# A change to a kernel

A Trainium2 kernel in raw Bass. Each change is traced through the code before it is run; then its result is given, and at the end why.

## The reference

~~~python
import numpy as np
import jax
import jax.numpy as jnp
def _softmax(x, axis=-1):
    return jax.nn.softmax(x, axis=axis)
def _gelu(x):
    return jax.nn.gelu(x, approximate=True)
def _silu(x):
    return jax.nn.silu(x)
def _sigmoid(x):
    return jax.nn.sigmoid(x)
def _layernorm(x, axis=-1, eps=1e-05):
    m = jnp.mean(x, axis=axis, keepdims=True)
    v = jnp.var(x, axis=axis, keepdims=True)
    return (x - m) / jnp.sqrt(v + eps)
def _scatter_add(tgt, idx, src, axis=0):
    return tgt.at[idx].add(src)
def _segment_sum(src, seg, n):
    return jax.ops.segment_sum(src, seg, n)
kernel_name = 'mk_rec_standalone_d1_rec_r8_c248be'
def setup_inputs(seed: int=0):
    np.random.seed(seed)
    _w = jnp.asarray
    def _rec_inputs():
        import jax
        import jax.numpy as jnp
        _rk = jax.random.key(seed)
        r_feature = -0.0002422 + 0.999987 * jax.random.normal(jax.random.fold_in(_rk, 1), (512, 200, 64), jnp.float32)
        return r_feature
    r_feature = _rec_inputs()
    def _L0_rec_setup():
        import jax, jax.numpy as jnp
        import numpy as np
        B, F, E = (256, 200, 64)
        key = jax.random.key(seed)
        k1, k2 = jax.random.split(key)
        feature = jax.random.normal(k1, (B, F, E), dtype=jnp.float32)
        weight = 0.01 * jax.random.normal(k2, (F, E, E), dtype=jnp.float32)
        return {'feature': feature, 'weight': weight}
    _L0_rec_all = _L0_rec_setup()
    _L0_rec_in = {k: v for k, v in _L0_rec_all.items() if k in ('weight',)}
    del _L0_rec_all
    return {'r_feature': r_feature, 'L0_rec_weight': _L0_rec_in['weight']}
def reference(r_feature, L0_rec_weight):
    import jax
    import jax.numpy as jnp
    def _L0_rec_ref(feature, weight):
        import jax, jax.numpy as jnp
        import numpy as np
        B, F, E = (256, 200, 64)
        bilinear = jnp.einsum('bie,ied->bid', feature, weight)
        out = jnp.einsum('bid,bjd->bij', bilinear, feature)
        return out
    y = _L0_rec_ref(r_feature, L0_rec_weight)
    return y
_drawn_inputs = setup_inputs
def setup_inputs(seed=0):
    import zlib
    import numpy as np
    out = dict(_drawn_inputs(seed))
    spreads = {}
    factors = {}
    for name, (base, spread) in spreads.items():
        noise = np.random.default_rng([zlib.crc32(name.encode()), seed]).standard_normal(out[name].shape)
        drawn = base * np.exp(spread * noise) if base else spread * noise
        out[name] = jnp.asarray(drawn.astype(out[name].dtype))
    for name, factor in factors.items():
        out[name] = (out[name] * factor).astype(out[name].dtype)
    return out
~~~

## The kernel

This version passes the check below.

~~~python
import concourse.bass as bass
from concourse import mybir
F32 = mybir.dt.float32
BATCH, FIELDS, EMB = 512, 200, 64
GROUPS = 4
HALVES = 2
QUADS = BATCH // GROUPS // 4
SLOTS_PER_HALF = 2 * QUADS
TOP, MID, TAIL = 128, 64, 8
TAIL_TILE = 32
LOW_ROWS, TOP_ROWS = range(TOP, FIELDS), range(0, TOP)
BANK = 512
BANK_PAIRS = 4
BANK_FIELDS = BANK // SLOTS_PER_HALF
MIX_UNIT = 2 * BANK_FIELDS
MIX_UNITS = {"low": -(-len(LOW_ROWS) // MIX_UNIT), "top": len(TOP_ROWS) // MIX_UNIT}
UNITS = {"mid": QUADS // 2, "tail": QUADS // 4, "top": QUADS}
SLOTS = 4
ROUNDS = {part: units // 2 // SLOTS for part, units in UNITS.items()}
DMAS = {"mid": 1, "tail": 4, "top": 1}
PARTS = ("mid", "tail", "top")
MIXES = sum(MIX_UNITS.values())
SCORES = sum(UNITS.values())
ENGINE_SCORES = SCORES // 2
SLOT_OUTS = 16 * sum(ROUNDS[p] * DMAS[p] for p in PARTS)
FREE = 1
W_PIECES = ((TOP, FIELDS), (0, TOP))
X_PIECES = 8
PIECE_QUADS = QUADS // X_PIECES
X_LOADS = 16 * X_PIECES
def scores_before(part):
    return sum(UNITS[p] for p in PARTS[:PARTS.index(part)])
def outs_before(part):
    return 16 * sum(ROUNDS[p] * DMAS[p] for p in PARTS[:PARTS.index(part)])
def mix_units(chunk):
    rows = LOW_ROWS if chunk == "low" else TOP_ROWS
    for u in range(MIX_UNITS[chunk]):
        first = rows[0] + u * MIX_UNIT
        yield u, first, min(MIX_UNIT, rows[-1] + 1 - first)
def engine_mixes(chunk, engine, before=None):
    units = MIX_UNITS[chunk] if before is None else before
    return sum(u % 2 == engine for u in range(units))
def group_mixes(engine):
    return engine_mixes("low", engine) + engine_mixes("top", engine)
def half_rows(h):
    return slice(h * EMB, (h + 1) * EMB)
def build(nc, x, weight, out_top, out_mid, out_tail):
    sb = lambda name, shape: nc.alloc_sbuf_tensor(name, shape, F32)
    w_sb = sb("w_sb", [128, FIELDS, EMB])
    x_sb = sb("x_sb", [128, 2, QUADS, FIELDS, 2])
    mixed = sb("mixed", [128, QUADS, TOP, 2])
    tile = sb("tile", [128, SLOTS, 2, HALVES, 2, FIELDS])
    psum = nc.alloc_psum_tensor("psum", [128, 2 * BANK_PAIRS, BANK], F32)
    sem = nc.alloc_semaphore
    w_loaded = [sem(f"w_loaded{n}") for n in range(len(W_PIECES))]
    x_loaded = sem("x_loaded")
    mix_ready = sem("mix_ready")
    score_ready = sem("score_ready")
    mix_copied = [sem("mix_act"), sem("mix_dve")]
    score_copied = [sem("score_act"), sem("score_dve")]
    slot_out = [sem(f"slot_out{s}") for s in range(SLOTS)]
    with nc.Block() as block:
        @block.sync
        def _(sp):
            def load_x(g, piece):
                a = piece * PIECE_QUADS
                sp.dma_start(x_sb[:, g % 2, a:a + PIECE_QUADS], x[g, :, a:a + PIECE_QUADS]).then_inc(x_loaded, 16)
            def load_w(n):
                a, b = W_PIECES[n]
                sp.dma_start(w_sb[:, a:b, :], weight[:, a:b, :]).then_inc(w_loaded[n], 16)
            def write_tile(g, part, t):
                s = t % SLOTS
                done = FREE + g * ENGINE_SCORES + scores_before(part) // 2 + t + 1
                sp.wait_ge(score_copied[0], done)
                sp.wait_ge(score_copied[1], done)
                if part == "tail":
                    for c in range(4):
                        last = TAIL_TILE * (c + 1)
                        sp.dma_start(out_tail[g, t, c], tile[last - TAIL:last, s]).then_inc(slot_out[s], 16)
                else:
                    out = out_top if part == "top" else out_mid
                    sp.dma_start(out[g, t], tile[:, s]).then_inc(slot_out[s], 16)
            for piece in range(X_PIECES):
                load_x(0, piece)
            for n in range(len(W_PIECES)):
                load_w(n)
            for g in range(GROUPS):
                written = 0
                for part in PARTS:
                    for t in range(UNITS[part] // 2):
                        write_tile(g, part, t)
                        written += 1
                        if written % 3 == 0 and written // 3 <= X_PIECES and g + 1 < GROUPS:
                            load_x(g + 1, written // 3 - 1)
            for s in range(SLOTS):
                sp.wait_ge(slot_out[s], GROUPS * SLOT_OUTS)
        @block.tensor
        def _(pe):
            def mix(g, buf, chunk):
                pe.wait_ge(w_loaded[0 if chunk == "low" else 1], 16)
                for u, first, fields in mix_units(chunk):
                    if u < BANK_PAIRS:
                        before = g * ENGINE_SCORES + (0 if chunk == "low" else scores_before("top") // 2)
                        pe.wait_ge(score_copied[u % 2], FREE + before)
                    else:
                        engine = u % 2
                        before = engine_mixes("low", engine) if chunk == "top" else 0
                        before += engine_mixes(chunk, engine, u - BANK_PAIRS + 1)
                        pe.wait_ge(mix_copied[engine], g * group_mixes(engine) + before)
                    for n in range(fields):
                        bank, r = u % BANK_PAIRS * 2 + n // BANK_FIELDS, n % BANK_FIELDS
                        for h in range(HALVES):
                            last = nc.tensor.matmul(
                                psum[half_rows(h), bank, r * SLOTS_PER_HALF:(r + 1) * SLOTS_PER_HALF],
                                w_sb[half_rows(h), first + n, :], x_sb[half_rows(h), buf, :, first + n, :],
                                start=True, stop=True)
                    last.then_inc(mix_ready, 1)
            def score(g, buf, part, matmuls):
                chunk = "top" if part == "top" else "low"
                for engine in range(2):
                    done = engine_mixes("low", engine) + (engine_mixes("top", engine) if chunk == "top" else 0)
                    pe.wait_ge(mix_copied[engine], g * group_mixes(engine) + done)
                for u in range(UNITS[part]):
                    if part == "tail" or u >= BANK_PAIRS:
                        done = (scores_before(part) + u - BANK_PAIRS) // 2 + 1
                        pe.wait_ge(score_copied[u % 2], FREE + g * ENGINE_SCORES + done)
                    for partition, piece, rows, quad, pair in matmuls(u):
                        for h in range(HALVES):
                            last = nc.tensor.matmul(
                                psum[partition:partition + len(rows), u % BANK_PAIRS * 2 + h,
                                     piece * FIELDS:(piece + 1) * FIELDS],
                                mixed[half_rows(h), quad, rows[0]:rows[-1] + 1, pair],
                                x_sb[half_rows(h), buf, quad, :, pair],
                                start=True, stop=True)
                    last.then_inc(score_ready, 1)
            def mid_matmuls(u):
                return [(pair * MID, a, range(MID), 2 * u + a, pair) for a in range(2) for pair in range(2)]
            def tail_matmuls(u):
                rows = range(MID + TAIL - TAIL_TILE, MID + TAIL)
                return [((2 * q + pair) * TAIL_TILE, a, rows, 4 * u + 2 * a + q, pair)
                        for a in range(2) for q in range(2) for pair in range(2)]
            def top_matmuls(u):
                return [(0, pair, range(TOP), u, pair) for pair in range(2)]
            for g in range(GROUPS):
                buf = g % 2
                pe.wait_ge(x_loaded, (g + 1) * X_LOADS)
                mix(g, buf, "low")
                score(g, buf, "mid", mid_matmuls)
                score(g, buf, "tail", tail_matmuls)
                mix(g, buf, "top")
                score(g, buf, "top", top_matmuls)
        def copies(eng, copy, engine):
            def copy_mix(g, chunk):
                for u, first, fields in mix_units(chunk):
                    if u % 2 != engine:
                        continue
                    ready = g * MIXES + (MIX_UNITS["low"] if chunk == "top" else 0) + u + 1
                    eng.wait_ge(mix_ready, ready)
                    bank = u % BANK_PAIRS * 2
                    i = first - (TOP if chunk == "low" else 0)
                    source = psum[:, bank:bank + 2, :].rearrange(
                        "p b (r q s) -> p q (b r) s", r=BANK_FIELDS, q=QUADS)
                    copy(mixed[:, :, i:i + fields, :], source[:, :, 0:fields, :]).then_inc(mix_copied[engine], 1)
            def copy_scores(g, part, k, slots_used=True):
                for s in range(SLOTS):
                    u = 2 * s + engine
                    ready = g * SCORES + scores_before(part) + k * (2 * SLOTS) + u + 1
                    eng.wait_ge(score_ready, ready)
                    if slots_used:
                        out = g * SLOT_OUTS + outs_before(part) + k * (16 * DMAS[part])
                        eng.wait_ge(slot_out[s], out)
                    bank = u % BANK_PAIRS * 2
                    copy(tile[:, s, engine].rearrange("p h a j -> p h (a j)"),
                         psum[:, bank:bank + 2, 0:2 * FIELDS]).then_inc(score_copied[engine], 1)
            def copy_rounds(g, part, first=0):
                with eng.Fori(first, ROUNDS[part]) as k:
                    copy_scores(g, part, k)
            def copy_rest(g):
                copy_scores(g, "tail", 0)
                copy_mix(g, "top")
                copy_rounds(g, "top")
            eng.sem_inc(score_copied[engine], FREE)
            copy_mix(0, "low")
            copy_scores(0, "mid", 0, slots_used=False)
            copy_rounds(0, "mid", first=1)
            copy_rest(0)
            with eng.Fori(1, GROUPS) as g:
                copy_mix(g, "low")
                copy_rounds(g, "mid")
                copy_rest(g)
        @block.scalar
        def _(act):
            copies(act, nc.scalar.copy, 0)
        @block.vector
        def _(dve):
            copies(dve, nc.vector.tensor_copy, 1)
def kernel(r_feature, L0_rec_weight):
    import numpy as np
    import concourse.bacc as bacc
    from concourse.bass_utils import run_bass_kernel_spmd
    x = np.asarray(r_feature).reshape(GROUPS, HALVES, QUADS, 2, FIELDS, EMB)
    x = np.ascontiguousarray(x.transpose(0, 1, 5, 2, 4, 3)).reshape(GROUPS, HALVES * EMB, QUADS, FIELDS, 2)
    w = np.asarray(L0_rec_weight).transpose(1, 0, 2)
    w = np.ascontiguousarray(np.concatenate([w, w], axis=0))
    nc = bacc.Bacc("TRN2", target_bir_lowering=False, num_devices=1)
    shapes = {
        "top": (GROUPS, QUADS // 2, TOP, 2, HALVES, 2, FIELDS),
        "mid": (GROUPS, QUADS // 4, 2 * MID, 2, HALVES, 2, FIELDS),
        "tail": (GROUPS, QUADS // 8, 4, TAIL, 2, HALVES, 2, FIELDS),
    }
    args = [nc.dram_tensor("x_dram", x.shape, F32, kind="ExternalInput").ap(),
            nc.dram_tensor("w_dram", w.shape, F32, kind="ExternalInput").ap()]
    args += [nc.dram_tensor(f"out_{n}_dram", s, F32, kind="ExternalOutput").ap() for n, s in
             ((n, shapes[n]) for n in ("top", "mid", "tail"))]
    build(nc, *args)
    r = run_bass_kernel_spmd(nc, [{"x_dram": x, "w_dram": w}], core_ids=[0]).results[0]
    top = r["out_top_dram"].transpose(0, 4, 1, 3, 5, 2, 6).reshape(GROUPS, HALVES, QUADS, 2, TOP, FIELDS)
    mid = r["out_mid_dram"].reshape(GROUPS, QUADS // 4, 2, MID, 2, HALVES, 2, FIELDS)
    mid = mid.transpose(0, 5, 1, 4, 6, 2, 3, 7).reshape(GROUPS, HALVES, QUADS, 2, MID, FIELDS)
    tail = r["out_tail_dram"].reshape(GROUPS, QUADS // 8, 2, 2, TAIL, 2, HALVES, 2, FIELDS)
    tail = tail.transpose(0, 6, 1, 5, 7, 2, 3, 4, 8).reshape(GROUPS, HALVES, QUADS, 2, TAIL, FIELDS)
    return np.concatenate([top, mid, tail], axis=4).reshape(BATCH, FIELDS, FIELDS)
~~~

## The check

Each version is built for the chip and then run in the instruction-level simulator with its race detector on. The run must end, and the outputs must be finite and agree with the reference within bounds. A version can fail by a data race, a semaphore race, a deadlock, NaN or inf, wrong values, a read of memory that it has not written, or a refusal by the build. The simulator fills memory that was never written with NaN and refuses most reads of bytes that still belong to an earlier tile.

## Change 1, to the kernel above

~~~diff
--- before.py
+++ after.py
@@ -2,192 +2,246 @@
 from concourse import mybir
 F32 = mybir.dt.float32
 BATCH, FIELDS, EMB = 512, 200, 64
-GROUPS = 4
-HALVES = 2
-QUADS = BATCH // GROUPS // 4
-SLOTS_PER_HALF = 2 * QUADS
-TOP, MID, TAIL = 128, 64, 8
-TAIL_TILE = 32
-LOW_ROWS, TOP_ROWS = range(TOP, FIELDS), range(0, TOP)
+GROUPS, SLOTS = 8, 64
+MAIN, REST = 96, 8
+TOP = MAIN + REST
+PIECES = 3
+PIECE = MAIN // PIECES
+MIX = [(16 * m, 8, 2) for m in range(5)] + [(80, 4, 2), (88, 4, 2), (MAIN, 4, 1)]
+MIXES = len(MIX)
+MADE = FIELDS // 2
 BANK = 512
 BANK_PAIRS = 4
-BANK_FIELDS = BANK // SLOTS_PER_HALF
-MIX_UNIT = 2 * BANK_FIELDS
-MIX_UNITS = {"low": -(-len(LOW_ROWS) // MIX_UNIT), "top": len(TOP_ROWS) // MIX_UNIT}
-UNITS = {"mid": QUADS // 2, "tail": QUADS // 4, "top": QUADS}
-SLOTS = 4
-ROUNDS = {part: units // 2 // SLOTS for part, units in UNITS.items()}
-DMAS = {"mid": 1, "tail": 4, "top": 1}
-PARTS = ("mid", "tail", "top")
-MIXES = sum(MIX_UNITS.values())
-SCORES = sum(UNITS.values())
-ENGINE_SCORES = SCORES // 2
-SLOT_OUTS = 16 * sum(ROUNDS[p] * DMAS[p] for p in PARTS)
-FREE = 1
-W_PIECES = ((TOP, FIELDS), (0, TOP))
-X_PIECES = 8
-PIECE_QUADS = QUADS // X_PIECES
-X_LOADS = 16 * X_PIECES
-def scores_before(part):
-    return sum(UNITS[p] for p in PARTS[:PARTS.index(part)])
-def outs_before(part):
-    return 16 * sum(ROUNDS[p] * DMAS[p] for p in PARTS[:PARTS.index(part)])
-def mix_units(chunk):
-    rows = LOW_ROWS if chunk == "low" else TOP_ROWS
-    for u in range(MIX_UNITS[chunk]):
-        first = rows[0] + u * MIX_UNIT
-        yield u, first, min(MIX_UNIT, rows[-1] + 1 - first)
-def engine_mixes(chunk, engine, before=None):
-    units = MIX_UNITS[chunk] if before is None else before
-    return sum(u % 2 == engine for u in range(units))
-def group_mixes(engine):
-    return engine_mixes("low", engine) + engine_mixes("top", engine)
+UNIT_SAMPLES = 2
+SCORES = SLOTS // UNIT_SAMPLES
+MIX_AFTER = (7, 9, 12, 14, 17, 20, 22, 24)
+UNITS = SCORES + MIXES
+STEPS = 8
+STEP_SLOTS = SLOTS // STEPS
+STEP_UNITS = STEP_SLOTS // UNIT_SAMPLES
+NEXT_STEPS_AFTER = {28: 0, 30: 1}
+STEPS_AFTER = {STEP_UNITS * n + 2: n + 2 for n in range(STEPS - 2)}
+EXPANSIONS = 3
+TILE_UNITS = 2
+TILES = SCORES // TILE_UNITS
+TILE_SLOTS = 4
 def half_rows(h):
     return slice(h * EMB, (h + 1) * EMB)
-def build(nc, x, weight, out_top, out_mid, out_tail):
+def position(m):
+    return sum(width * banks for _, width, banks in MIX[:m])
+def engine_of(u):
+    return 0 if u % 2 == 0 or u % 8 == 7 else 1
+def fields_by_position():
+    made = [[], []]
+    for first, width, banks in MIX:
+        if first == MAIN:
+            for h in range(2):
+                made[h] += range(first + h * width, first + (h + 1) * width)
+        else:
+            for bank in range(banks):
+                for h in range(2):
+                    a = h * TOP + first + bank * width
+                    made[h ^ bank] += range(a, a + width)
+    return [made[h] + made[1 - h] for h in range(2)]
+def order(g):
+    for u in range(SCORES):
+        yield "score", g, u
+        if u in MIX_AFTER and g + 1 < GROUPS:
+            yield "mix", g + 1, MIX_AFTER.index(u)
+def count_copies():
+    copies, number = [], {}
+    units = [("mix", 0, m) for m in range(MIXES)] + [unit for g in range(GROUPS) for unit in order(g)]
+    a = d = 0
+    for n, (kind, g, k) in enumerate(units):
+        engine = 0 if kind == "mix" else engine_of(k)
+        a, d = a + (engine == 0), d + (engine == 1)
+        copies.append((a, d))
+        number[kind, g, k] = n
+    return copies, number
+COPIES, NUMBER = count_copies()
+STRIDE = [COPIES[MIXES - 1 + UNITS][e] - COPIES[MIXES - 1][e] for e in range(2)]
+def build(nc, x, x_rest, weight, weight_rest, out, out_rest):
     sb = lambda name, shape: nc.alloc_sbuf_tensor(name, shape, F32)
-    w_sb = sb("w_sb", [128, FIELDS, EMB])
-    x_sb = sb("x_sb", [128, 2, QUADS, FIELDS, 2])
-    mixed = sb("mixed", [128, QUADS, TOP, 2])
-    tile = sb("tile", [128, SLOTS, 2, HALVES, 2, FIELDS])
+    w_sb = sb("w_sb", [128, TOP, EMB])
+    x_in = sb("x_in", [128, TOP, SLOTS])
+    x_now = sb("x_now", [128, SLOTS, TOP])
+    made = sb("made", [128, 2, SLOTS, MADE])
+    mixed = sb("mixed", [128, SLOTS, FIELDS])
+    tile = sb("tile", [128, TILE_SLOTS, 2, TILE_UNITS, UNIT_SAMPLES * FIELDS])
     psum = nc.alloc_psum_tensor("psum", [128, 2 * BANK_PAIRS, BANK], F32)
     sem = nc.alloc_semaphore
-    w_loaded = [sem(f"w_loaded{n}") for n in range(len(W_PIECES))]
-    x_loaded = sem("x_loaded")
-    mix_ready = sem("mix_ready")
-    score_ready = sem("score_ready")
-    mix_copied = [sem("mix_act"), sem("mix_dve")]
-    score_copied = [sem("score_act"), sem("score_dve")]
-    slot_out = [sem(f"slot_out{s}") for s in range(SLOTS)]
+    zeroed = sem("zeroed")
+    w_loaded = [sem(f"w_loaded{p}") for p in range(PIECES + 1)]
+    x_loaded = [sem(f"x_loaded{p}") for p in range(PIECES + 1)]
+    x_placed = sem("x_placed")
+    mixed_placed = sem("mixed_placed")
+    unit_ready = sem("unit_ready")
+    copied = [sem("copied_act"), sem("copied_dve")]
+    slot_out = [sem(f"slot_out{s}") for s in range(TILE_SLOTS)]
+    def piece_of(m):
+        return MIX[m][0] // PIECE
     with nc.Block() as block:
         @block.sync
         def _(sp):
-            def load_x(g, piece):
-                a = piece * PIECE_QUADS
-                sp.dma_start(x_sb[:, g % 2, a:a + PIECE_QUADS], x[g, :, a:a + PIECE_QUADS]).then_inc(x_loaded, 16)
-            def load_w(n):
-                a, b = W_PIECES[n]
-                sp.dma_start(w_sb[:, a:b, :], weight[:, a:b, :]).then_inc(w_loaded[n], 16)
-            def write_tile(g, part, t):
-                s = t % SLOTS
-                done = FREE + g * ENGINE_SCORES + scores_before(part) // 2 + t + 1
-                sp.wait_ge(score_copied[0], done)
-                sp.wait_ge(score_copied[1], done)
-                if part == "tail":
-                    for c in range(4):
-                        last = TAIL_TILE * (c + 1)
-                        sp.dma_start(out_tail[g, t, c], tile[last - TAIL:last, s]).then_inc(slot_out[s], 16)
+            def load_x(g, p):
+                if p < PIECES:
+                    fields = slice(p * PIECE, (p + 1) * PIECE)
+                    sp.dma_start(x_in[:, fields, :], x[g, :, fields, :]).then_inc(x_loaded[p], 16)
                 else:
-                    out = out_top if part == "top" else out_mid
-                    sp.dma_start(out[g, t], tile[:, s]).then_inc(slot_out[s], 16)
-            for piece in range(X_PIECES):
-                load_x(0, piece)
-            for n in range(len(W_PIECES)):
-                load_w(n)
+                    sp.dma_start(x_in[half_rows(0), MAIN:TOP, :], x_rest[g]).then_inc(x_loaded[p], 16)
+            def load_w(p):
+                if p < PIECES:
+                    fields = slice(p * PIECE, (p + 1) * PIECE)
+                    sp.dma_start(w_sb[:, fields, :], weight[:, fields, :]).then_inc(w_loaded[p], 16)
+                else:
+                    sp.dma_start(w_sb[half_rows(0), MAIN:TOP, :], weight_rest[:]).then_inc(w_loaded[p], 16)
+            for p in range(PIECES + 1):
+                load_x(0, p)
+                load_w(p)
             for g in range(GROUPS):
-                written = 0
-                for part in PARTS:
-                    for t in range(UNITS[part] // 2):
-                        write_tile(g, part, t)
-                        written += 1
-                        if written % 3 == 0 and written // 3 <= X_PIECES and g + 1 < GROUPS:
-                            load_x(g + 1, written // 3 - 1)
-            for s in range(SLOTS):
-                sp.wait_ge(slot_out[s], GROUPS * SLOT_OUTS)
+                for t in range(TILES):
+                    k = g * TILES + t
+                    s = k % TILE_SLOTS
+                    for u in range(TILE_UNITS * t, TILE_UNITS * (t + 1)):
+                        e = engine_of(u)
+                        sp.wait_ge(copied[e], COPIES[NUMBER["score", g, u]][e])
+                    sp.dma_start(out[g, t], tile[0:MAIN, s]).then_inc(slot_out[s], 16)
+                    sp.dma_start(out_rest[g, t], tile[MAIN:TOP, s, 0]).then_inc(slot_out[s], 16)
+                    if g + 1 < GROUPS and t == (5 if g == 0 else 0):
+                        sp.wait_ge(x_placed, STEPS * (g + 1))
+                        sp.wait_ge(unit_ready, NUMBER["mix", g, MIXES - 1] + 1)
+                        for p in range(PIECES + 1):
+                            load_x(g + 1, p)
+            for s in range(TILE_SLOTS):
+                sp.wait_ge(slot_out[s], 32 * (GROUPS * TILES // TILE_SLOTS))
+        @block.gpsimd
+        def _(pool):
+            nc.gpsimd.memset(x_in[half_rows(1), MAIN:TOP, :], 0.0).then_inc(zeroed, 1)
+            pool.wait_ge(zeroed, 1)
+            for g in range(GROUPS):
+                for p in range(PIECES + 1):
+                    pool.wait_ge(x_loaded[p], 16 * (g + 1))
+                for c in range(STEPS):
+                    if g > 0:
+                        pool.wait_ge(unit_ready, NUMBER["score", g - 1, (c + 1) * STEP_UNITS - 1] + 1)
+                    slots = slice(c * STEP_SLOTS, (c + 1) * STEP_SLOTS)
+                    nc.gpsimd.tensor_copy(
+                        x_now[:, slots, :], x_in[:, :, slots].rearrange("p f s -> p s f")).then_inc(x_placed, 1)
         @block.tensor
         def _(pe):
-            def mix(g, buf, chunk):
-                pe.wait_ge(w_loaded[0 if chunk == "low" else 1], 16)
-                for u, first, fields in mix_units(chunk):
-                    if u < BANK_PAIRS:
-                        before = g * ENGINE_SCORES + (0 if chunk == "low" else scores_before("top") // 2)
-                        pe.wait_ge(score_copied[u % 2], FREE + before)
+            def banks_free(n, g=None):
+                old = n - BANK_PAIRS
+                for e in range(2):
+                    if old >= 0 and (old == 0 or COPIES[old][e] > COPIES[old - 1][e]):
+                        if g is None:
+                            yield copied[e], COPIES[old][e]
+                        else:
+                            yield copied[e], g * STRIDE[e] + (COPIES[old][e] - STRIDE[e])
+            def mix(n, m):
+                first, width, banks = MIX[m]
+                bank = n % BANK_PAIRS * 2
+                for r in range(width):
+                    for swap in range(2):
+                        for h in range(1 if first == MAIN else 2):
+                            field = first + swap * width + r
+                            last = nc.tensor.matmul(
+                                psum[half_rows(h ^ swap), bank + (swap if banks == 2 else 0),
+                                     r * SLOTS:(r + 1) * SLOTS],
+                                w_sb[half_rows(h), field, :], x_in[half_rows(h), field, :],
+                                start=True, stop=True)
+                last.then_inc(unit_ready, 1)
+            def score(n, u):
+                bank = n % BANK_PAIRS * 2
+                for a in range(UNIT_SAMPLES):
+                    slot = UNIT_SAMPLES * u + a
+                    for h, rows in enumerate((TOP, MAIN)):
+                        last = nc.tensor.matmul(
+                            psum[0:rows, bank + h, a * FIELDS:(a + 1) * FIELDS],
+                            x_now[half_rows(h), slot, 0:rows], mixed[half_rows(h), slot, :], start=True, stop=True)
+                last.then_inc(unit_ready, 1)
+            def wait_step(g, u):
+                if u % STEP_UNITS == 0:
+                    steps = u // STEP_UNITS + 1
+                    pe.wait_ge(x_placed, g * STEPS + steps)
+                    pe.wait_ge(mixed_placed, g * (EXPANSIONS * STEPS) + EXPANSIONS * steps)
+            for m in range(MIXES):
+                n = NUMBER["mix", 0, m]
+                for free, value in banks_free(n):
+                    pe.wait_ge(free, value)
+                pe.wait_ge(x_loaded[piece_of(m)], 16)
+                pe.wait_ge(w_loaded[piece_of(m)], 16)
+                mix(n, m)
+            with pe.Fori(0, GROUPS - 1) as g:
+                x_there = 16 * g + 32
+                pe.compute_val(x_there)
+                for kind, to, k in order(1):
+                    n = NUMBER[kind, to, k]
+                    (free, value), = banks_free(n, g)
+                    pe.compute_val(value)
+                    if kind == "mix":
+                        pe.wait_ge(w_loaded[piece_of(k)], 16)
+                        pe.wait_ge(free, value)
+                        pe.wait_ge(x_loaded[piece_of(k)], x_there)
+                        mix(n, k)
                     else:
-                        engine = u % 2
-                        before = engine_mixes("low", engine) if chunk == "top" else 0
-                        before += engine_mixes(chunk, engine, u - BANK_PAIRS + 1)
-                        pe.wait_ge(mix_copied[engine], g * group_mixes(engine) + before)
-                    for n in range(fields):
-                        bank, r = u % BANK_PAIRS * 2 + n // BANK_FIELDS, n % BANK_FIELDS
-                        for h in range(HALVES):
-                            last = nc.tensor.matmul(
-                                psum[half_rows(h), bank, r * SLOTS_PER_HALF:(r + 1) * SLOTS_PER_HALF],
-                                w_sb[half_rows(h), first + n, :], x_sb[half_rows(h), buf, :, first + n, :],
-                                start=True, stop=True)
-                    last.then_inc(mix_ready, 1)
-            def score(g, buf, part, matmuls):
-                chunk = "top" if part == "top" else "low"
-                for engine in range(2):
-                    done = engine_mixes("low", engine) + (engine_mixes("top", engine) if chunk == "top" else 0)
-                    pe.wait_ge(mix_copied[engine], g * group_mixes(engine) + done)
-                for u in range(UNITS[part]):
-                    if part == "tail" or u >= BANK_PAIRS:
-                        done = (scores_before(part) + u - BANK_PAIRS) // 2 + 1
-                        pe.wait_ge(score_copied[u % 2], FREE + g * ENGINE_SCORES + done)
-                    for partition, piece, rows, quad, pair in matmuls(u):
-                        for h in range(HALVES):
-                            last = nc.tensor.matmul(
-                                psum[partition:partition + len(rows), u % BANK_PAIRS * 2 + h,
-                                     piece * FIELDS:(piece + 1) * FIELDS],
-                                mixed[half_rows(h), quad, rows[0]:rows[-1] + 1, pair],
-                                x_sb[half_rows(h), buf, quad, :, pair],
-                                start=True, stop=True)
-                    last.then_inc(score_ready, 1)
-            def mid_matmuls(u):
-                return [(pair * MID, a, range(MID), 2 * u + a, pair) for a in range(2) for pair in range(2)]
-            def tail_matmuls(u):
-                rows = range(MID + TAIL - TAIL_TILE, MID + TAIL)
-                return [((2 * q + pair) * TAIL_TILE, a, rows, 4 * u + 2 * a + q, pair)
-                        for a in range(2) for q in range(2) for pair in range(2)]
-            def top_matmuls(u):
-                return [(0, pair, range(TOP), u, pair) for pair in range(2)]
+                        pe.wait_ge(free, value)
+                        wait_step(g, k)
+                        score(n, k)
+            for _, g, u in order(GROUPS - 1):
+                n = NUMBER["score", g, u]
+                for free, value in banks_free(n):
+                    pe.wait_ge(free, value)
+                wait_step(g, u)
+                score(n, u)
+        def copies(eng, copy, engine):
+            def score(g, u):
+                n = NUMBER["score", g, u]
+                k = g * TILES + u // TILE_UNITS
+                eng.wait_ge(unit_ready, n + 1)
+                if k >= TILE_SLOTS:
+                    eng.wait_ge(slot_out[k % TILE_SLOTS], 32 * (k // TILE_SLOTS))
+                bank = n % BANK_PAIRS * 2
+                copy(tile[0:TOP, k % TILE_SLOTS, :, u % TILE_UNITS, :],
+                     psum[0:TOP, bank:bank + 2, 0:UNIT_SAMPLES * FIELDS]).then_inc(copied[engine], 1)
+            def mix(g, m):
+                _, width, banks = MIX[m]
+                n = NUMBER["mix", g, m]
+                bank = n % BANK_PAIRS * 2
+                if m == 0 and g >= 2:
+                    eng.wait_ge(mixed_placed, EXPANSIONS * STEPS * (g - 1))
+                eng.wait_ge(unit_ready, n + 1)
+                at = position(m)
+                copy(made[:, g % 2, :, at:at + width * banks].rearrange("p s (k r) -> p s k r", k=banks),
+                     psum[:, bank:bank + banks, 0:width * SLOTS].rearrange("p k (r s) -> p s k r", s=SLOTS)
+                     ).then_inc(copied[engine], 1)
+            def place(g, c):
+                if c == 0:
+                    eng.wait_ge(copied[0], COPIES[NUMBER["mix", g, MIXES - 1]][0])
+                if g > 0:
+                    eng.wait_ge(unit_ready, NUMBER["score", g - 1, (c + 1) * STEP_UNITS - 1] + 1)
+                slots = slice(c * STEP_SLOTS, (c + 1) * STEP_SLOTS)
+                copy(mixed[:, slots, 0:MADE], made[:, g % 2, slots, :]).then_inc(mixed_placed, 1)
+                for h in range(2):
+                    copy(mixed[half_rows(h), slots, MADE:FIELDS],
+                         made[half_rows(1 - h), g % 2, slots, :]).then_inc(mixed_placed, 1)
+            if engine == 0:
+                for m in range(MIXES):
+                    mix(0, m)
+            else:
+                for c in NEXT_STEPS_AFTER.values():
+                    place(0, c)
             for g in range(GROUPS):
-                buf = g % 2
-                pe.wait_ge(x_loaded, (g + 1) * X_LOADS)
-                mix(g, buf, "low")
-                score(g, buf, "mid", mid_matmuls)
-                score(g, buf, "tail", tail_matmuls)
-                mix(g, buf, "top")
-                score(g, buf, "top", top_matmuls)
-        def copies(eng, copy, engine):
-            def copy_mix(g, chunk):
-                for u, first, fields in mix_units(chunk):
-                    if u % 2 != engine:
+                for kind, to, k in order(g):
+                    if kind == "mix":
+                        if engine == 0:
+                            mix(to, k)
                         continue
-                    ready = g * MIXES + (MIX_UNITS["low"] if chunk == "top" else 0) + u + 1
-                    eng.wait_ge(mix_ready, ready)
-                    bank = u % BANK_PAIRS * 2
-                    i = first - (TOP if chunk == "low" else 0)
-                    source = psum[:, bank:bank + 2, :].rearrange(
-                        "p b (r q s) -> p q (b r) s", r=BANK_FIELDS, q=QUADS)
-                    copy(mixed[:, :, i:i + fields, :], source[:, :, 0:fields, :]).then_inc(mix_copied[engine], 1)
-            def copy_scores(g, part, k, slots_used=True):
-                for s in range(SLOTS):
-                    u = 2 * s + engine
-                    ready = g * SCORES + scores_before(part) + k * (2 * SLOTS) + u + 1
-                    eng.wait_ge(score_ready, ready)
-                    if slots_used:
-                        out = g * SLOT_OUTS + outs_before(part) + k * (16 * DMAS[part])
-                        eng.wait_ge(slot_out[s], out)
-                    bank = u % BANK_PAIRS * 2
-                    copy(tile[:, s, engine].rearrange("p h a j -> p h (a j)"),
-                         psum[:, bank:bank + 2, 0:2 * FIELDS]).then_inc(score_copied[engine], 1)
-            def copy_rounds(g, part, first=0):
-                with eng.Fori(first, ROUNDS[part]) as k:
-                    copy_scores(g, part, k)
-            def copy_rest(g):
-                copy_scores(g, "tail", 0)
-                copy_mix(g, "top")
-                copy_rounds(g, "top")
-            eng.sem_inc(score_copied[engine], FREE)
-            copy_mix(0, "low")
-            copy_scores(0, "mid", 0, slots_used=False)
-            copy_rounds(0, "mid", first=1)
-            copy_rest(0)
-            with eng.Fori(1, GROUPS) as g:
-                copy_mix(g, "low")
-                copy_rounds(g, "mid")
-                copy_rest(g)
+                    if engine_of(k) == engine:
+                        score(g, k)
+                    if engine == 1 and k in STEPS_AFTER:
+                        place(g, STEPS_AFTER[k])
+                    if engine == 1 and k in NEXT_STEPS_AFTER and g + 1 < GROUPS:
+                        place(g + 1, NEXT_STEPS_AFTER[k])
         @block.scalar
         def _(act):
             copies(act, nc.scalar.copy, 0)
@@ -198,25 +252,23 @@
     import numpy as np
     import concourse.bacc as bacc
     from concourse.bass_utils import run_bass_kernel_spmd
-    x = np.asarray(r_feature).reshape(GROUPS, HALVES, QUADS, 2, FIELDS, EMB)
-    x = np.ascontiguousarray(x.transpose(0, 1, 5, 2, 4, 3)).reshape(GROUPS, HALVES * EMB, QUADS, FIELDS, 2)
+    x = np.asarray(r_feature).reshape(GROUPS, SLOTS, FIELDS, EMB).transpose(0, 3, 2, 1)
+    x_main = np.ascontiguousarray(np.concatenate([x[:, :, 0:MAIN], x[:, :, TOP:FIELDS]], axis=1))
+    x_rest = np.ascontiguousarray(x[:, :, MAIN:TOP])
     w = np.asarray(L0_rec_weight).transpose(1, 0, 2)
-    w = np.ascontiguousarray(np.concatenate([w, w], axis=0))
+    w_main = np.ascontiguousarray(np.concatenate([w[:, 0:MAIN], w[:, TOP:FIELDS]], axis=0))
+    w_rest = np.ascontiguousarray(w[:, MAIN:TOP])
     nc = bacc.Bacc("TRN2", target_bir_lowering=False, num_devices=1)
-    shapes = {
-        "top": (GROUPS, QUADS // 2, TOP, 2, HALVES, 2, FIELDS),
-        "mid": (GROUPS, QUADS // 4, 2 * MID, 2, HALVES, 2, FIELDS),
-        "tail": (GROUPS, QUADS // 8, 4, TAIL, 2, HALVES, 2, FIELDS),
-    }
-    args = [nc.dram_tensor("x_dram", x.shape, F32, kind="ExternalInput").ap(),
-            nc.dram_tensor("w_dram", w.shape, F32, kind="ExternalInput").ap()]
-    args += [nc.dram_tensor(f"out_{n}_dram", s, F32, kind="ExternalOutput").ap() for n, s in
-             ((n, shapes[n]) for n in ("top", "mid", "tail"))]
+    inputs = {"x_dram": x_main, "x_rest_dram": x_rest, "w_dram": w_main, "w_rest_dram": w_rest}
+    args = [nc.dram_tensor(n, a.shape, F32, kind="ExternalInput").ap() for n, a in inputs.items()]
+    shapes = {"out_dram": (GROUPS, TILES, MAIN, 2, TILE_UNITS, UNIT_SAMPLES * FIELDS),
+              "out_rest_dram": (GROUPS, TILES, REST, TILE_UNITS, UNIT_SAMPLES * FIELDS)}
+    args += [nc.dram_tensor(n, s, F32, kind="ExternalOutput").ap() for n, s in shapes.items()]
     build(nc, *args)
-    r = run_bass_kernel_spmd(nc, [{"x_dram": x, "w_dram": w}], core_ids=[0]).results[0]
-    top = r["out_top_dram"].transpose(0, 4, 1, 3, 5, 2, 6).reshape(GROUPS, HALVES, QUADS, 2, TOP, FIELDS)
-    mid = r["out_mid_dram"].reshape(GROUPS, QUADS // 4, 2, MID, 2, HALVES, 2, FIELDS)
-    mid = mid.transpose(0, 5, 1, 4, 6, 2, 3, 7).reshape(GROUPS, HALVES, QUADS, 2, MID, FIELDS)
-    tail = r["out_tail_dram"].reshape(GROUPS, QUADS // 8, 2, 2, TAIL, 2, HALVES, 2, FIELDS)
-    tail = tail.transpose(0, 6, 1, 5, 7, 2, 3, 4, 8).reshape(GROUPS, HALVES, QUADS, 2, TAIL, FIELDS)
-    return np.concatenate([top, mid, tail], axis=4).reshape(BATCH, FIELDS, FIELDS)
+    r = run_bass_kernel_spmd(nc, [inputs], core_ids=[0]).results[0]
+    main = r["out_dram"].reshape(GROUPS, TILES, MAIN, 2, TILE_UNITS, UNIT_SAMPLES, FIELDS)
+    main = main.transpose(3, 0, 1, 4, 5, 6, 2).reshape(2, BATCH, FIELDS, MAIN)
+    rest = r["out_rest_dram"].reshape(GROUPS, TILES, REST, TILE_UNITS, UNIT_SAMPLES, FIELDS)
+    rest = rest.transpose(0, 1, 3, 4, 5, 2).reshape(BATCH, FIELDS, REST)
+    rows = [np.argsort(fields) for fields in fields_by_position()]
+    return np.concatenate([main[0][:, rows[0]], rest[:, rows[0]], main[1][:, rows[1]]], axis=2)
~~~

### Trace

1. Hunks in diff order.
- Constants: GROUPS 4 becomes 8, SLOTS 64, fields split 96+8+96; MIX lists eight mix units, MIX_AFTER interleaves them with 32 score units.
- Helpers: `engine_of`, `order`, `count_copies` give COPIES, NUMBER and STRIDE, the arithmetic of the waits on `copied` and `unit_ready`.
- SBUF: w_sb, x_in, x_now, made, mixed, tile. Semaphores: zeroed, w_loaded[4], x_loaded[4], x_placed, mixed_placed, unit_ready, copied[2], slot_out[4].
- sync: loads per piece, tile writes, next group's load at `t == (5 if g == 0 else 0)`.
- gpsimd: new; a memset and the transposing copy x_in to x_now.
- tensor: mixes of group 0, then a Fori of scores of g and mixes of g+1, then the last group's scores.
- copies: Python-unrolled score, mix and place.
- Host: x_main, x_rest, w_main, w_rest, two outputs.

2. Space, bytes per partition. w_sb, x_in and x_now are 104*64*4 = 26624 each, 79872 in all. made is 2*64*100*4 = 51200 and mixed is 64*200*4 = 51200. tile is 4*2*2*400*4 = 25600. The total is 207872. The Trainium skill's SBUF page gives about 208 KiB usable, so about 5,000 bytes remain; the passing kernel summed to 51200+102400+32768+25600 = 211968, which is more. PSUM stays at eight banks. Space fits.

3. Numbering. Mixes of group 0 are n = 0..7, all on engine 0, so COPIES[7] = (8, 0). `order(0)` yields score 0..7, then, as 7 is in MIX_AFTER, mix (1,0), then score 8, score 9, mix (1,1), score 10, 11, 12, mix (1,2), and so on. Hence score (0,u) is n = 8+u for u up to 7, mix (1,0) is 16, score 8 is 17, score 9 is 18, mix (1,1) is 19, score 10 is 20 and score 11 is 21. A group has 40 units, a multiple of 4, so bank pairs repeat identically between trips.

4. Startup of x_in. `memset(x_in[half_rows(1), MAIN:TOP, :], 0.0)` fills partitions 64..127, fields 96..103. `load_x` fills the other regions: x_main on all partitions for fields 0..95, and x_rest on partitions 0..63. The Pool waits on zeroed and on all four x_loaded before reading. Nothing overlaps and nothing is read unwritten.

5. Group 0 mixes. m = 0..3 use pairs 0..3 freely; m = 4..7 wait copied[0] >= 1..4. Matmuls of the two w halves write the same bank but opposite psum halves, hence different quadrants. Engine 0 copies each after `wait_ge(unit_ready, n + 1)`; the result lands in made[:, 0]. The positions sum to 5*16+8+8+4 = 100 = MADE.

6. Does the first Fori trip wait for too little? At g = 0, score 1 has n = 49 in `order(1)` numbering and old = 45, score (0,29) of engine 1. Engine 1 has odd u except u%8 == 7: 12 units, of which 29 is the last, so the value is 12-12 = 0. That leaves pair 1, held by mix 5, unguarded by this wait alone. But score 0 first ran `wait_step(0, 0)`: mixed_placed >= 3. The DVE's `place(0, 0)` raises that only after `wait_ge(copied[0], COPIES[NUMBER["mix", g, MIXES - 1]][0])`, i.e. 8. All mixes are copied by then, so the bank is free through the chain.

7. Does a score copy read PSUM never written? The copy takes rows 0..103 of both banks while the h = 1 matmul writes only rows 0..95. Rows 96..103 of the odd banks were filled over 512 columns by mixes 0..3, each of width 8 and two banks. The data is stale but finite, and `tile[MAIN:TOP, s, 0]` sends only h = 0. No NaN arises.

8. Place supply. DVE does place(0,0) and place(0,1) first, then STEPS_AFTER = {2: 2, 6: 3, 10: 4, ...}. PE needs step 0 at u = 0, step 1 at u = 4 and step 2 at u = 8. Steps 0 and 1 precede everything; step 2 follows k = 2. Scores 0..7 are therefore able to run. The copies of u = 0..7 use tile slots k = 0..3, below TILE_SLOTS, with no slot wait.

9. What does mix (1,0) wait for? It comes right after score 7 in the PE's stream. In trip g = 0 `x_there = 16 * g + 32` is 32, and the PE runs `pe.wait_ge(x_loaded[piece_of(k)], x_there)` with piece_of(0) = 0. x_loaded[0] is 16 from load_x(0, 0). Only load_x(1, 0) on the sync queue can raise it to 32.

10. When does sync issue load_x(1, 0)? Under `if g + 1 < GROUPS and t == (5 if g == 0 else 0)`, after the tile write of t = 5, so after the waits of t = 0..5. Tiles 0..3 cover u = 0..7 and proceed. Tile 4 covers u = 8, 9: engine_of(8) = 0. copied[0] counted 8 mixes, then u = 0, 2, 4, 6, 7, giving 13; mix (1,0) makes 14 and score 8 makes 15. So the wait is copied[0] >= 15.

11. Can copied[0] reach 15? It stands at 13 after score 7. The ACT stream next does `mix(1, 0)`, which waits unit_ready >= 17; PE's unit_ready is at 16 and its next unit is mix (1,0). PE waits for x_loaded[0] >= 32, sync waits for copied[0] >= 15, ACT waits for PE. The cycle is PE -> sync -> ACT -> PE. Does anything else increment x_loaded[0]? The only increments are in `load_x`, called only from sync. The wait on x_placed >= 8 is not the problem, as the Pool finishes group 0's eight steps without PE. The issue order on sync is fixed in the printed loop, so no schedule escapes.

12. Would later groups be healthy? For g >= 1, t = 0 waits only for scores 0 and 1, before mix (g+1,0). They need x_placed >= 8(g+1), whose steps wait for scores of g-1 alone. Only the first trip is closed into a cycle.

13. Remaining places, briefly. unit_ready has one incrementer, PE; each copied semaphore has one engine; slot_out is waited at full multiples of 32 and both DMAs of a slot finish before the next round. made is double-buffered and guarded by `m == 0 and g >= 2`. No Pool operand is in PSUM, and copies read PSUM from one tensor input only. Nothing found ahead of score 8 races.

14. Weighing. The sync loop's load point at t = 5 lies behind scores 8..11, yet the PE needs that load before score 8. This holds on every schedule, in the first group. The legality of `compute_val` depends on builder code that is not printed; for every n in `order(1)` one engine only changes, so the one-pair unpacking holds. The forecast is a hang in group 0, with PE stopped at mix (1,0).

Verdict before the run: it deadlocks (chance of passing: 3 in 100).

### Result

The version deadlocked.

~~~text
DeadlockException: Deadlock detected!
simulate(): machine quiescent with 41 timeline(s) still parked — deadlock:
  core 0 I-1085: parked on SemWait { wait: SyncWait { sync_type: semaphore, id: 105, ant_name: Some("x_loaded0"), wait_mode: sem_ge_reg, wait_value: None, wait_reg: Some("PE_tmp_1004") }, receive_overhead_ns: 29 }
  core 0 I-1731: parked on SemWait { wait: SyncWait { sync_type: semaphore, id: 111, ant_name: Some("unit_ready"), wait_mode: sem_ge_imm, wait_value: Some(17), wait_reg: None }, receive_overhead_ns: 8 }
  core 0 I-2335: parked on SemWait { wait: SyncWait { sync_type: semaphore, id: 111, ant_name: Some("unit_ready"), wait_mode: sem_ge_imm, wait_value: Some(19), wait_reg: None }, receive_overhead_ns: 11 }
[cut]
~~~

## Trying a fix

Steps 9 to 11 found it: I-1085 on x_loaded0 is the PE at mix (1,0), and I-1731 on unit_ready 17 is ACT's copy of it. The cut hides sync. `load_x(1, p)` must precede tile 4's waits; t = 3 is the last such point.

~~~diff
--- before.py
+++ after.py
@@ -108,5 +108,5 @@
                     sp.dma_start(out[g, t], tile[0:MAIN, s]).then_inc(slot_out[s], 16)
                     sp.dma_start(out_rest[g, t], tile[MAIN:TOP, s, 0]).then_inc(slot_out[s], 16)
-                    if g + 1 < GROUPS and t == (5 if g == 0 else 0):
+                    if g + 1 < GROUPS and t == (3 if g == 0 else 0):
                         sp.wait_ge(x_placed, STEPS * (g + 1))
                         sp.wait_ge(unit_ready, NUMBER["mix", g, MIXES - 1] + 1)
~~~

Tile 3 needs copied[0] >= 13, reached before mix (1,0). The two waits before the load, x_placed >= 8 and unit_ready >= 8, still protect x_in and need neither mix (1,0) nor score 8, so the cycle opens. No count or byte changes. The remaining risk lies in code the hang hid: later trips of the PE loop, the half-swapped layout and the host's reordering. Their waits and positions agree when recounted. Chance of passing: 88 in 100.

The patched version passed the check.

The run confirms that with the load at t = 3 the program ends and its outputs agree; it was not run on a chip. The patch cures the fault and keeps the whole change. In group 0 the stores of tiles 4 and 5 now stand behind sync's waits for `x_placed` and `unit_ready`. Any t from 0 to 3 precedes tile 4's waits too; none but 3 was run.

## Why change 1 failed

The deciding rule is the code's own order of waits on each queue: a wait must not stand ahead of work that it depends on. The Trainium skill's page on debugging hangs names an unsatisfiable set of semaphore waits as a cause, so a chip would hang too (not run). Before the change `x_sb` was double-buffered and the PE first waited for group g + 1 after all scores of group g, so sync's store waits needed nothing from the next load.

The trace in hindsight. Steps 9 to 11 decided it, and the printed parked waits of PE and ACT match them.

Step 14 left the legality of `compute_val` to unseen builder code. The result settles that: the program was built and simulated, and the PE parked on a register-valued wait. Step 12's claim that later groups are healthy is borne out by the patched version, which passes with t = 0 kept for them. Its "alone" leaves out that the Pool's steps of group g also wait for group g's loads, and that sync waits for `unit_ready` of mix (g,7); sync issues those loads and the PE runs that mix during group g - 1, so no cycle closes there.

Step 6 holds but leaves out a nearer guard: in the first trip score 0 already waits for `copied[0]` >= 34 - 28 = 6, which covers mix 5.

To carry over. When a queue that stores results also issues the next group's loads, check that no wait ahead of a load depends, directly or through other queues, on work that the PE queues behind its own wait for that load; count the first trip separately where its load point differs.
